# A change to a kernel

A Trainium2 kernel in Tile for eight cores. Each change is traced through the code before it is run; then its result is given, and at the end why.

## The inputs

From the reference program:

~~~python
kernel_name = 'mk_flamingo_gated_d1_seqx_r2_a8a510'
~~~

The reference program's inputs, by name, type and shape, before any split over the cores:

~~~text
x: bfloat16 [2, 2048, 512]
ctx_1024: bfloat16 [2, 154, 512]
g_xattn: bfloat16 [1]
g_ffn: bfloat16 [1]
L0_ffn_gate_w: bfloat16 [8, 512]
L0_ffn_expert_w: bfloat16 [8, 512, 512]
~~~

## The kernel

This version passes the check below.

~~~python
import contextlib
import numpy as np
import ml_dtypes
import concourse.bass as bass
from concourse import mybir
A = mybir.AluOpType
AF = mybir.ActivationFunctionType
AX = mybir.AxisListType
F32 = mybir.dt.float32
BF = mybir.dt.bfloat16
BIG = 1e30
R, T, C = 154, 2048, 512
NCH, W = 32, 64
S = R + NCH - 1
NU = 9
NG, FL = 14, 14
GF0 = [round(g * (S - FL) / (NG - 1)) for g in range(NG)]
RP = 160
EPS = 1e-5
PERM = np.concatenate([np.r_[0:39], np.r_[115:154], np.r_[39:115]])
def input_shard_spec():
    return {"x": ("core_a", None, None), "ctx_1024": ("core_a", None, None)}
def constants():
    k = {}
    k["ident"] = np.eye(128, dtype=np.float32)
    sel = np.zeros((4, 128, 2, NG, 128), np.float32)
    rowi = np.zeros((4, 128, FL), np.float32)
    for q in range(4):
        for g in range(NG):
            for u in range(NU):
                c = 8 * q + u - 1
                m = NU * g + u
                if c < 0:
                    rowi[q, m, :] = -1.0
                    continue
                sel[q, 64 + c, 0, g, m] = 1.0
                sel[q, 32 + (NCH - 1 - c), 1, g, m] = 1.0
                rowi[q, m, :] = GF0[g] + np.arange(FL) - c
    k["sel"] = sel.reshape(4, 128, 2 * NG * 128)
    k["rowi"] = rowi
    kill = np.zeros((64, 1), np.float32)
    kill[[0, 32], 0] = BIG
    k["kill"] = kill
    ones = np.zeros((24, 78), np.float32)
    ones[[3, 7, 11], :] = 1.0
    k["onesel"] = ones
    k["iota"] = np.broadcast_to(np.r_[PERM, -1, -1].astype(np.float32), (128, R + 2)).copy()
    s16 = np.zeros((16, 128), np.float32)
    sr = np.zeros((78, 10, 128), np.float32)
    for e in range(8):
        s16[e, 16 * e:16 * e + 16] = 1.0
        for m in range(10):
            for i in range(16):
                r = 16 * (m % 5) + i
                if r < (78, 76)[m // 5]:
                    sr[r, m, 16 * e + i] = 1.0
    k["sel16"] = s16
    k["selr"] = sr.reshape(78, 1280)
    return k
def kernel(tc, ins, outs):
    nc = tc.nc
    K = constants()
    bfc = lambda a: a.astype(ml_dtypes.bfloat16)
    d_ident = nc.inline_tensor(K["ident"], name="c_ident")
    d_sel = nc.inline_tensor(K["sel"], name="c_sel")
    d_rowi = nc.inline_tensor(K["rowi"], name="c_rowi")
    d_kill = nc.inline_tensor(K["kill"], name="c_kill")
    d_ones = nc.inline_tensor(bfc(K["onesel"]), name="c_ones")
    d_identb = nc.inline_tensor(bfc(K["ident"]), name="c_identb")
    d_iota = nc.inline_tensor(K["iota"], name="c_iota")
    es = contextlib.ExitStack()
    order = contextlib.ExitStack()
    order.enter_context(tc.manual_schedule())
    with es:
        P = es.enter_context(tc.sbuf_pool(name="main", bufs=1))
        pT = es.enter_context(tc.psum_pool(name="pT", bufs=2))
        pD = es.enter_context(tc.psum_pool(name="pD", bufs=3))
        early = contextlib.ExitStack()
        pE = early.enter_context(tc.psum_pool(name="pE", bufs=2))
        E0 = early.enter_context(tc.sbuf_pool(name="early", bufs=1))
        wave = contextlib.ExitStack()
        WV = wave.enter_context(tc.sbuf_pool(name="wave", bufs=1, side="right"))
        late = contextlib.ExitStack()
        L0 = late.enter_context(tc.sbuf_pool(name="late", bufs=1, side="right"))
        x = ins["x"][0]
        ctx = ins["ctx_1024"][0]
        pid = nc.sync.partition_id()
        q = pid % 4
        ORDER = (0, 3, 1, 2)
        xn, xT = {}, {}
        xv = x.rearrange("(n t p) c -> n p t c", p=128, t=4)
        def load_nat(n):
            xn[n] = E0.tile([128, 4, C], BF, name=f"xn{n}")
            for z in range(2):
                nc.sync.dma_start(out=xn[n][:, 2 * z:2 * z + 2, :], in_=xv[n][:, 2 * z:2 * z + 2, :])
        junk = P.tile([128, 512], BF, name="junk")
        nc.vector.memset(junk[:], 0.0)
        identb = P.tile([128, 128], BF, name="identb")
        nc.scalar.dma_start(out=identb[:], in_=d_identb[:])
        cx = [P.tile([78, C], BF, name="cx0"), P.tile([76, C], BF, name="cx1")]
        nc.scalar.dma_start(out=cx[0][0:39, :], in_=ctx[0:39, :])
        nc.scalar.dma_start(out=cx[0][39:78, :], in_=ctx[115:154, :])
        kill = P.tile([64, 1], F32, name="kill")
        nc.scalar.dma_start(out=kill[:], in_=d_kill[:])
        ident = P.tile([128, 128], F32, name="ident")
        ones24 = P.tile([24, 78], BF, name="ones24")
        nc.scalar.dma_start(out=ones24[:], in_=d_ones[:])
        load_nat(0)
        load_nat(3)
        nc.sync.dma_start(out=cx[1][:], in_=ctx[39:115, :])
        nc.sync.dma_start(out=ident[:], in_=d_ident[:])
        load_nat(1)
        load_nat(2)
        for n in (1, 2):
            xT[n] = E0.tile([128, 4, 512], BF, name=f"xT{n}")
            for k in range(4):
                nc.sync.dma_start_transpose(xT[n][:, k, :], x[n * 512:(n + 1) * 512, k * 128:(k + 1) * 128])
        xq = P.tile([128, 4, C], BF, name="xq")
        gw = P.tile([8, C], BF, name="gw")
        def load_q():
            nc.sync.dma_start(out=xq[:], in_=x.rearrange("(q b p) c -> q p b c", q=4, p=128)[bass.ds(q, 1)].rearrange("o p b c -> (o p) b c"))
            nc.sync.dma_start(out=gw[:], in_=ins["L0_ffn_gate_w"][:])
        wv = ins["L0_ffn_expert_w"].rearrange("(z e) d c -> z (e d) c", z=2)
        WTs = [L0.tile([128, 4, 2048], BF, name=f"WT{z}") for z in range(2)]
        wparts = iter([(z, k) for z in range(2) for k in range(4)])
        def load_w():
            z, k = next(wparts)
            nc.sync.dma_start_transpose(WTs[z][:, k, :], wv[z, :, k * 128:(k + 1) * 128])
        warm = P.tile([1, 1], F32, name="warm")
        nc.scalar.activation(warm[:], junk[0:1, 0:1], AF.Sqrt)
        pj = pE.tile([128, 512], F32, name="pj", bufs=1)
        def spin(n, to=None):
            for _ in range(n):
                nc.tensor.matmul((to or pj)[:], junk[:, 0:128], junk[:], start=True, stop=True)
        def transpose_x(n, t, eng):
            if n not in xT:
                xT[n] = E0.tile([128, 4, 512], BF, name=f"xT{n}")
            pt = pE.tile([128, 4, 128], BF, name="ptx")
            for k in range(4):
                nc.tensor.transpose(pt[:, k, :], xn[n][:, t, k * 128:(k + 1) * 128], identb[:])
            eng(xT[n][:, :, t * 128:(t + 1) * 128], pt[:])
            if n == 0 or t < 2:
                spin(1)
        dD = nc.dram_tensor("dD", [2, 4, 170, 512], F32)
        dDv = dD[:].rearrange("h n r c -> (h n) r c")
        big = E0.tile([8, 512], F32, name="big")
        nc.gpsimd.memset(big[:], BIG)
        for r0 in (0, 162):
            nc.gpsimd.dma_start(out=dDv[:, r0:r0 + 8, :].rearrange("a r c -> r a c"),
                                in_=big[:].unsqueeze(1).to_broadcast([8, 8, 512]))
        g2 = P.tile([128, 2], BF, name="g2")
        nc.gpsimd.dma_start(out=g2[:, 0:1], in_=ins["g_xattn"][:].unsqueeze(0).to_broadcast([128, 1]))
        nc.gpsimd.dma_start(out=g2[:, 1:2], in_=ins["g_ffn"][:].unsqueeze(0).to_broadcast([128, 1]))
        DR = WV.tile([128, S + 1, W + 1], F32, name="DR")
        Dk, rt = DR[0:64], DR[64:128]
        NB = 4
        mt = [P.tile([64, W + 1], F32, name=f"mt{i}") for i in range(NB)]
        nc.gpsimd.memset(Dk[:, 0:24, :], BIG)
        nc.gpsimd.memset(Dk[:, 161:S + 1, :], BIG)
        nc.gpsimd.tensor_copy(Dk[:, 0:S, 0:1], kill[:].unsqueeze(2).to_broadcast([64, S, 1]))
        nc.gpsimd.memset(mt[0][:], BIG)
        nc.gpsimd.memset(mt[0][0:1, 1:2], 0.0)
        nc.gpsimd.memset(mt[0][32:33, 1:2], 0.0)
        nc.gpsimd.memset(rt[:, 0, :], BIG)
        ctxTa = P.tile([128, 4, R + 1], BF, name="ctxTa")
        nc.gpsimd.memset(ctxTa[:, :, R:R + 1], 1.0)
        ctxTd = P.tile([128, 4, R], BF, name="ctxTd")
        augA = P.tile([24, R], BF, name="augA")
        augD = P.tile([24, R], BF, name="augD")
        cvs = {}
        def context_sums(b, nr, c0):
            Qc = E0.tile([78, 4], F32, name=f"Qc{b}")
            sq = E0.tile([78, C], BF, name="sq", bufs=2)
            nc.vector.memset(Qc[:], 0.0)
            nc.vector.memset(Qc[:, 1:2], 1.0)
            nc.scalar.activation(sq[0:nr, :], cx[b][:], AF.Square, accum_out=Qc[0:nr, 0:1])
            nc.scalar.activation(sq[0:nr, :], cx[b][:], AF.Copy, accum_out=Qc[0:nr, 2:3])
            cv = E0.tile([78, 24], BF, name=f"cv{b}")
            r1 = E0.tile([78, 4], F32, name=f"r1{b}")
            r2 = E0.tile([78, 4], F32, name=f"r2{b}")
            nc.gpsimd.tensor_copy(cv[:, 0:4], Qc[:])
            nc.gpsimd.tensor_tensor(r1[:], Qc[:], cv[:, 0:4], A.subtract)
            nc.gpsimd.tensor_copy(cv[:, 4:8], cv[:, 0:4])
            nc.gpsimd.tensor_copy(cv[:, 12:16], r1[:])
            nc.gpsimd.tensor_copy(cv[:, 8:12], cv[:, 0:4])
            nc.gpsimd.tensor_tensor(r2[:], r1[:], cv[:, 12:16], A.subtract)
            nc.gpsimd.tensor_copy(cv[:, 16:20], cv[:, 12:16])
            nc.gpsimd.tensor_copy(cv[:, 20:24], r2[:])
            cvs[b] = cv
        def context_t(b, nr, c0):
            pt = pT.tile([128, 4, 128], BF, name="pt", tag="t")
            for k in range(4):
                nc.tensor.transpose(pt[:, k, 0:nr], cx[b][:, k * 128:(k + 1) * 128], identb[0:nr, 0:nr])
            nc.scalar.copy(ctxTa[:, :, c0:c0 + nr], pt[:, :, 0:nr])
            nc.scalar.copy(ctxTd[:, :, c0:c0 + nr], pt[:, :, 0:nr][:, :, ::-1])
        def context_a(b, nr, c0):
            pa = pT.tile([24, 128], BF, name="pa", tag="t")
            nc.tensor.transpose(pa[:, 0:nr], cvs[b][0:nr, :], identb[0:nr, 0:nr])
            nc.scalar.copy(augA[:, c0:c0 + nr], pa[:, 0:nr])
            nc.scalar.copy(augD[:, c0:c0 + nr], pa[:, 0:nr][:, ::-1])
        BL = ((0, 78, 0), (1, 76, 78))
        taug, R2 = {}, {}
        def bn(st, ns, lo, hi):
            for i in range(lo, hi):
                nc.vector.bn_stats(st[:, i, :], xn[ns[i // 4]][:, i % 4, :])
        def act_bn(st, ns, tiles):
            k = len(tiles)
            sm = E0.tile([128, k, 2], F32, name="sm")
            for j, i in enumerate(tiles):
                for v, f in enumerate((AF.Copy, AF.Square)):
                    junk2 = E0.tile([128, C], BF, name="junk2", bufs=2)
                    nc.scalar.activation(junk2[:], xn[ns[i // 4]][:, i % 4, :], f, accum_out=sm[:, j, v:v + 1])
            t = tiles[0]
            sl = st[:, t:t + k, :]
            nc.gpsimd.tensor_scalar(sl[:, :, 1], sm[:, :, 0], 1.0 / C, None, A.mult)
            sq2 = E0.tile([128, k], F32, name="sq2")
            nc.gpsimd.memset(sl[:, :, 5], 0.0)
            nc.gpsimd.tensor_tensor(sq2[:], sl[:, :, 1], sm[:, :, 0], A.mult)
            nc.gpsimd.tensor_copy(sl[:, :, 4], sl[:, :, 1])
            nc.gpsimd.tensor_tensor(sl[:, :, 2], sm[:, :, 1], sq2[:], A.subtract)
        def stats(st, ns, between=None):
            Q = E0.tile([128, 8, 4], F32, name="Q", bufs=2)
            w = [E0.tile([128, 8], F32, name=f"w{i}", bufs=2) for i in range(5)]
            me, mo = st[:, :, 1], st[:, :, 4]
            nc.vector.tensor_tensor(w[1][:], me, mo, A.subtract)
            nc.vector.tensor_tensor(w[2][:], st[:, :, 2], st[:, :, 5], A.add)
            nc.vector.tensor_tensor(w[0][:], me, mo, A.add)
            nc.vector.scalar_tensor_tensor(w[1][:], w[1][:], 0.25, w[1][:], A.mult, A.mult)
            nc.vector.tensor_scalar(w[2][:], w[2][:], 1.0 / C, EPS, A.mult, A.add)
            nc.vector.tensor_scalar(Q[:, :, 2], w[0][:], -0.5, None, A.mult)
            nc.vector.tensor_tensor(w[2][:], w[2][:], w[1][:], A.add)
            nc.scalar.activation(w[4][:], w[2][:], AF.Sqrt)
            if between:
                between()
            nc.vector.tensor_scalar(w[1][:], w[2][:], -EPS, -256.0, A.add, A.mult)
            nc.vector.reciprocal(w[3][:], w[4][:])
            nc.vector.tensor_scalar(Q[:, :, 0], w[4][:], -0.5, None, A.mult)
            nc.vector.tensor_scalar(Q[:, :, 3], w[3][:], -2.0, None, A.mult)
            nc.vector.tensor_tensor(Q[:, :, 1], w[1][:], w[3][:], A.mult)
            V = E0.tile([128, 8, 24], BF, name="V", bufs=2)
            e1 = E0.tile([128, 8, 4], F32, name="e1", bufs=2)
            nc.vector.tensor_copy(V[:, :, 0:4], Q[:])
            nc.vector.tensor_tensor(e1[:], Q[:], V[:, :, 0:4], A.subtract)
            nc.vector.tensor_copy(V[:, :, 4:8], e1[:])
            nc.vector.tensor_tensor(V[:, :, 8:12], e1[:], V[:, :, 4:8], A.subtract)
            nc.vector.tensor_copy(V[:, :, 12:20], V[:, :, 0:8])
            nc.vector.tensor_copy(V[:, :, 20:24], V[:, :, 0:4])
            return Q, V
        def scale_rows(n):
            pr = pT.tile([78, 512], F32, name="pr", tag="t")
            nc.tensor.matmul(pr[:], ones24[:], taug[n][:], start=True, stop=True)
            return pr
        def keep_scale(n, pr):
            R2[n] = E0.tile([78, 512], F32, name=f"R2{n}")
            nc.scalar.copy(R2[n][:], pr[:])
        def rows_of(V, ns):
            for i, n in enumerate(ns):
                pv = pE.tile([24, 512], BF, name="pv", tag="ptx")
                for t in range(4):
                    nc.tensor.transpose(pv[:, t * 128:(t + 1) * 128], V[:, 4 * i + t, :], identb[:])
                taug[n] = E0.tile([24, 512], BF, name=f"taug{n}")
                (nc.vector.tensor_copy if n in (3, 1) else nc.scalar.copy)(taug[n][:], pv[:])
        def dots(b, h, n):
            _, nr, c0 = BL[b]
            cT = ctxTd if h == 0 else ctxTa
            m = n if h == 0 else 3 - n
            rv = (lambda ap: ap) if h == 0 else (lambda ap: ap[:, ::-1])
            pd = pD.tile([78, 512], F32, name="pd", tag="d")
            for k in range(4):
                nc.tensor.matmul(pd[0:nr, :], cT[:, k, c0:c0 + nr], rv(xT[m][:, k, :]), start=(k == 0), stop=False)
            return pd
        def dist(jobs, vec, pds=None):
            def front(i):
                b, h, n = jobs[i]
                _, nr, c0 = BL[b]
                au = augD if h == 0 else augA
                m = n if h == 0 else 3 - n
                rv = (lambda ap: ap) if h == 0 else (lambda ap: ap[:, ::-1])
                pd = pds[i] if pds else dots(b, h, n)
                if vec:
                    keep_scale(m, scale_rows(m))
                nc.tensor.matmul(pd[0:nr, :], au[:, c0:c0 + nr], rv(taug[m][:]), start=False, stop=True)
                dq = E0.tile([78, 512], F32, name="dq", bufs=3)
                if vec:
                    nc.vector.scalar_tensor_tensor(dq[0:nr, :], pd[0:nr, :], 0.0, rv(R2[m][0:nr, :]), A.min, A.mult)
                else:
                    dn = E0.tile([78, 512], F32, name="dn", bufs=3)
                    nc.scalar.activation(dn[0:nr, :], pd[0:nr, :], AF.Relu, scale=-1.0)
                    nc.gpsimd.tensor_tensor(dq[0:nr, :], dn[0:nr, :], rv(R2[m][0:nr, :]), A.mult)
                return dq
            def back(i, dq):
                b, h, n = jobs[i]
                nr = BL[b][1]
                de = E0.tile([78, 512], F32, name="de", bufs=3)
                nc.scalar.activation(de[0:nr, :], dq[0:nr, :], AF.Sqrt, scale=1.0 if vec else -1.0)
                if b == 0:
                    nc.scalar.dma_start(out=dD[h, n, 123:162, :], in_=de[39:78, :])
                    nc.scalar.dma_start(out=dD[h, n, 8:47, :], in_=de[0:39, :])
                else:
                    nc.scalar.dma_start(out=dD[h, n, 47:123, :], in_=de[0:76, :])
                if i % 2 == 1:
                    for g in range(2):
                        fetch(g, n, *((0, 39) if b == 0 else (39, 77)))
                    load_q() if b == 0 and n == 0 else load_w()
            q = []
            for i in range(len(jobs)):
                q.append(front(i))
                if i >= 1:
                    back(i - 1, q[i - 1])
            back(len(jobs) - 1, q[-1])
        def fetch(h, n, a, b):
            off = ((h * 4 + n) * 170 + 161 - a) * 512
            src = bass.AP(dD, off, [[512 + W, 8], [-512, b - a], [1, W]])
            l0 = 32 * h + 8 * n
            nc.sync.dma_start(out=Dk[l0:l0 + 8, 8 * n + a:8 * n + b, 1:W + 1], in_=src)
        rot = [31] + list(range(31))
        def step(s):
            m = mt[s % NB]
            nc.vector.tensor_tensor_scan(rt[:, s + 1, :], m[:], Dk[:, s, :], BIG, A.min, A.add)
            if s + 1 < S:
                m1 = mt[(s + 1) % NB]
                nc.vector.stream_shuffle(m1[:, 0:1], rt[:, s + 1, W:W + 1], rot)
                nc.vector.tensor_tensor(m1[:, 1:W + 1], rt[:, s + 1, 0:W], rt[:, s + 1, 1:W + 1], A.min)
            nc.vector.tensor_tensor(Dk[32:64, s, 0:W], rt[32:64, s + 1, 0:W], rt[32:64, s, 0:W], A.min)
            if s == 0:
                nc.vector.memset(Dk[32:33, 0, 0:1], 0.0)
        sts = [E0.tile([128, 8, 6], F32, name=f"st{i}") for i in range(2)]
        spin(8)
        context_sums(*BL[0])
        context_t(*BL[0])
        for t in range(4):
            transpose_x(0, t, nc.scalar.copy)
        bn(sts[0], (0, 3), 0, 8)
        transpose_x(3, 0, nc.scalar.copy)
        transpose_x(3, 1, nc.scalar.copy)
        context_a(*BL[0])
        def rest():
            for t in (2, 3):
                transpose_x(3, t, nc.vector.tensor_copy)
        Q0, V0 = stats(sts[0], (0, 3), rest)
        d0 = dots(0, 0, 0)
        d1 = dots(0, 1, 0)
        act_bn(sts[1], (1, 2), (0, 1))
        rows_of(V0, (0, 3))
        bn(sts[1], (1, 2), 2, 3)
        dist([(0, 0, 0), (0, 1, 0)], True, (d0, d1))
        act_bn(sts[1], (1, 2), (7,))
        bn(sts[1], (1, 2), 3, 7)
        context_sums(*BL[1])
        d0 = dots(0, 0, 1)
        d1 = dots(0, 1, 1)
        spin(3)
        Q1, V1 = stats(sts[1], (1, 2))
        step(0)
        context_t(*BL[1])
        rows_of(V1, (1, 2))
        step(1)
        dist([(0, 0, 1), (0, 1, 1)], True, (d0, d1))
        context_a(*BL[1])
        dist([(0, h, n) for n in (2, 3) for h in range(2)] + [(1, h, n) for n in range(4) for h in range(2)], False)
        load_w()
        for a, b in ((77, 115), (115, 161)):
            for n in range(4):
                for h in range(2):
                    fetch(h, n, a, b)
        d16 = nc.inline_tensor(bfc(K["sel16"]), name="c_sel16")
        dsr = nc.inline_tensor(bfc(K["selr"]), name="c_selr")
        sel16 = P.tile([16, 128], BF, name="sel16")
        nc.sync.dma_start(out=sel16[:], in_=d16[:])
        selr = P.tile([78, 10, 128], BF, name="selr")
        nc.sync.dma_start(out=selr[:], in_=dsr[:].rearrange("p (m c) -> p m c", m=10))
        early.close()
        X0 = es.enter_context(tc.sbuf_pool(name="products", bufs=1))
        pS = es.enter_context(tc.psum_pool(name="pS", bufs=1))
        pj = pS.tile([128, 512], F32, name="pj2")
        th = P.tile([128, 2], F32, name="th")
        nc.scalar.activation(th[:], g2[:], AF.Tanh)
        xqT = P.tile([128, 4, 512], BF, name="xqT")
        for b in range(4):
            pt = pT.tile([128, 4, 128], BF, name="ptq", tag="t")
            for k in range(4):
                nc.tensor.transpose(pt[:, k, :], xq[:, b, k * 128:(k + 1) * 128], identb[:])
            nc.scalar.copy(xqT[:, :, b * 128:(b + 1) * 128], pt[:])
        gT = P.tile([128, 4, 8], BF, name="gT")
        pg = pT.tile([128, 4, 8], BF, name="pg", tag="t")
        for k in range(4):
            nc.tensor.transpose(pg[:, k, :], gw[:, k * 128:(k + 1) * 128], identb[0:8, 0:8])
        nc.scalar.copy(gT[:], pg[:])
        mhalf = P.tile([128, 1], F32, name="mhalf")
        nc.gpsimd.memset(mhalf[:], -0.5)
        onesb = P.tile([128, 128], BF, name="onesb")
        nc.gpsimd.memset(onesb[:], 1.0)
        psg = pT.tile([128, 8], F32, name="psg", tag="t")
        for k in range(4):
            nc.tensor.matmul(psg[:], onesb[:], gT[:, k, :], start=(k == 0), stop=(k == 3))
        SG = P.tile([128, 8], F32, name="SG")
        nc.scalar.copy(SG[:], psg[:])
        iota = P.tile([128, R + 2], F32, name="iota")
        nc.gpsimd.dma_start(out=iota[:], in_=d_iota[:])
        XG = P.tile([128, 4, 8], F32, name="XG")
        px = pT.tile([128, 4, 8], F32, name="px", tag="t")
        for b in range(4):
            for k in range(4):
                nc.tensor.matmul(px[:, b, :], xqT[:, k, b * 128:(b + 1) * 128], gT[:, k, :], start=(k == 0), stop=(k == 3))
        nc.scalar.copy(XG[:], px[:])
        blocks = ((0, 78, 0), (1, 77, 78))
        CWd = nc.dram_tensor("CWd", [8, RP, C], BF)
        zero = L0.tile([3, 8, C], BF, name="zero")
        nc.gpsimd.memset(zero[:], 0.0)
        nc.gpsimd.dma_start(out=CWd[:, 78:80, :].rearrange("e i c -> i e c"), in_=zero[0:2])
        nc.gpsimd.dma_start(out=CWd[:, 157:160, :].rearrange("e i c -> i e c"), in_=zero[:])
        CG = [P.tile([nr, 16], BF, name=f"CG{b}") for b, nr, _ in blocks]
        tscale = P.tile([128, 1], F32, name="tscale")
        nc.gpsimd.memset(tscale[64:128, :], 1.0)
        nc.gpsimd.tensor_copy(tscale[0:76, :], th[0:76, 0:1])
        for b, nr, c0 in blocks:
            ts = th[0:nr, 0:1] if b == 0 else tscale[0:nr, :]
            pc = pT.tile([nr, 8], F32, name="pc", tag="t")
            for k in range(4):
                nc.tensor.matmul(pc[:], ctxTa[:, k, c0:c0 + nr], gT[:, k, :], start=(k == 0), stop=(k == 3))
            cg = P.tile([nr, 8], F32, name=f"cgf{b}")
            nc.scalar.mul(cg[:], pc[:], ts)
            nc.gpsimd.tensor_copy(CG[b][:, 0:8], cg[:])
            nc.gpsimd.tensor_tensor(CG[b][:, 8:16], cg[:], CG[b][:, 0:8], A.subtract)
        CWp = X0.tile([128, 10, 512], BF, name="CWp")
        XW = X0.tile([128, 4, 8, 512], BF, name="XW")
        for z in range(2):
            WT = WTs[z]
            for b, nr, c0 in blocks:
                ts = th[0:nr, 0:1] if b == 0 else tscale[0:nr, :]
                cwt = L0.tile([nr, 4, 512], BF, name=f"cwt{b}")
                for e in range(4):
                    pw = pD.tile([nr, 512], F32, name="pw", tag="d")
                    for k in range(4):
                        nc.tensor.matmul(pw[:], ctxTa[:, k, c0:c0 + nr], WT[:, k, e * 512:(e + 1) * 512], start=(k == 0), stop=(k == 3))
                    nc.scalar.mul(cwt[:, e, :], pw[:], ts)
                nc.gpsimd.dma_start(out=CWd[4 * z:4 * z + 4, 80 * b:80 * b + nr, :].rearrange("e i c -> i e c"), in_=cwt[:])
            for b in range(4):
                for e in range(4):
                    pw = pD.tile([128, 512], F32, name="pw", tag="d")
                    for k in range(4):
                        nc.tensor.matmul(pw[:], xqT[:, k, b * 128:(b + 1) * 128], WT[:, k, e * 512:(e + 1) * 512], start=(k == 0), stop=(k == 3))
                    nc.scalar.copy(XW[:, b, 4 * z + e, :], pw[:])
        for e in range(8):
            nc.gpsimd.dma_start(out=CWp[16 * e:16 * e + 16, :, :], in_=CWd[e].rearrange("(m i) c -> i m c", i=16))
        SW16 = P.tile([16, C], BF, name="SW16")
        nc.gpsimd.memset(SW16[0:8, :], 0.0)
        nc.gpsimd.dma_start(out=SW16[8:16, :], in_=CWd[:, 156, :])
        late.close()
        nc.scalar.activation(warm[:], th[0:1, 0:1], AF.Exp)
        for t in range(2, S):
            step(t)
        SR = es.enter_context(tc.sbuf_pool(name="search", bufs=1))
        sel = SR.tile([128, 2, NG, 128], F32, name="sel")
        nc.sync.dma_start(out=sel[:], in_=d_sel[bass.ds(q, 1), :, :].rearrange("o p (a g m) -> (o p) a g m", a=2, g=NG))
        rowi = P.tile([128, FL], F32, name="rowi")
        nc.sync.dma_start(out=rowi[:], in_=d_rowi[bass.ds(q, 1), :, :].rearrange("o p f -> (o p) f"))
        FH = FL // 2
        pH = wave.enter_context(tc.psum_pool(name="pH", bufs=1))
        H = [pH.tile([128, FH, W], F32, name=f"H{j}") for j in range(2)]
        jobs = []
        for g in range(NG):
            for j in range(2):
                f = GF0[g] + FH * j
                jobs.append((max(f + FH - 1, S - 1 - f), g, j, f))
        jobs.sort()
        cnt = [0, 0]
        for _, g, j, f in jobs:
            cnt[j] += 1
            nrev = DR[:, S - f - FH:S - f, 0:W][:, ::-1, ::-1]
            nc.tensor.matmul(H[j][:], sel[:, 0, g, :], DR[:, f + 1:f + 1 + FH, 1:W + 1], start=(cnt[j] == 1), stop=False)
            nc.tensor.matmul(H[j][:], sel[:, 1, g, :], nrev, start=False, stop=(cnt[j] == NG))
        hm = SR.tile([128, 2, W], F32, name="hm")
        for j in range(2):
            nc.vector.tensor_reduce(hm[:, j, :], H[j][:].rearrange("p f k -> p k f"), AX.X, A.min)
        hmin = SR.tile([128, W], F32, name="hmin")
        nc.vector.tensor_tensor(hmin[:], hm[:, 0, :], hm[:, 1, :], A.min)
        NM = NG * NU
        spin(4)
        p1 = pT.tile([W, 128], F32, name="p1", tag="t")
        nc.tensor.transpose(p1[:], hmin[:], ident[:])
        Eq = SR.tile([128, FL, W], BF, name="Eq")
        for j in range(2):
            nc.vector.tensor_tensor(Eq[:, FH * j:FH * j + FH], H[j][:], hmin[:].unsqueeze(1).to_broadcast([128, FH, W]), A.is_equal)
        nc.vector.tensor_tensor(Eq[:], Eq[:], rowi[:].unsqueeze(2).to_broadcast([128, FL, W]), A.mult)
        hx = SR.tile([128, W], F32, name="hx")
        nc.vector.tensor_reduce(hx[:], Eq[:].rearrange("p f k -> p k f"), AX.X, A.max)
        spin(8)
        p3 = pT.tile([W, 128], F32, name="p3", tag="t")
        nc.tensor.transpose(p3[:], hx[:], ident[:])
        spin(14)
        best = SR.tile([W, NU], F32, name="best")
        gu = lambda t: t[:, 0:NM].rearrange("p (g u) -> p g u", g=NG)
        nc.vector.tensor_reduce(best[:], gu(p1).rearrange("p g u -> p u g"), AX.X, A.min)
        win = SR.tile([W, NG, NU], F32, name="win")
        nc.vector.tensor_tensor(win[:], gu(p1), best[:].unsqueeze(1).to_broadcast([W, NG, NU]), A.is_equal)
        nc.vector.tensor_tensor(win[:], win[:], gu(p3), A.mult)
        hi = P.tile([W, NU], F32, name="hi")
        nc.vector.tensor_reduce(hi[:], win[:].rearrange("p g u -> p u g"), AX.X, A.max)
        sh = P.tile([W, NU], F32, name="sh")
        nc.vector.stream_shuffle(sh[:], hi[:], rot)
        lo = P.tile([W, NU], F32, name="lo")
        nc.vector.scalar_tensor_tensor(lo[:, 1:NU], sh[:, 1:NU], 1.0, hi[:, 1:NU], A.add, A.min)
        sx = P.tile([W, NU], F32, name="sx")
        nc.vector.tensor_copy(sx[0:1, 1:NU], sh[32:33, 0:NU - 1])
        nc.vector.tensor_copy(sx[32:33, 1:NU], sh[0:1, 1:NU])
        for k in (0, 32):
            nc.vector.scalar_tensor_tensor(lo[k:k + 1, 1:NU], sx[k:k + 1, 1:NU], 1.0, hi[k:k + 1, 1:NU], A.add, A.min)
        hl = P.tile([128, 2, 4], F32, name="hl")
        for m in range(2):
            for n, v in enumerate((hi, lo)):
                (nc.vector.tensor_copy if n else nc.scalar.copy)(
                    hl[W * m:W * m + W, n, :], v[:, 1:NU].rearrange("k (b m) -> k m b", m=2)[:, m, :])
        wave.close()
        TL = es.enter_context(tc.sbuf_pool(name="tail", bufs=3, side="right"))
        xout = TL.tile([128, 4, C], BF, name="xout", bufs=1)
        every = TL.tile([128, 4, 8, C], BF, name="every", bufs=1)
        pR = es.enter_context(tc.psum_pool(name="pR", bufs=2))
        D = [dict() for _ in range(4)]
        def path(b):
            ge = TL.tile([128, R + 2], BF, name="ge")
            M = TL.tile([128, R + 2], BF, name="M")
            nc.vector.tensor_scalar(ge[:], iota[:], hl[:, 1, b:b + 1], None, A.is_ge)
            nc.vector.scalar_tensor_tensor(M[:], iota[:], hl[:, 0, b:b + 1], ge[:], A.is_le, A.mult)
            pm = pT.tile([78, 2, 128], BF, name="pm", tag="t")
            for h in range(2):
                nc.tensor.transpose(pm[:, h, :], M[:, 78 * h:78 * h + 78], identb[:])
            Pn = TL.tile([78, 2, 128], BF, name="Pn", bufs=4)
            nc.scalar.copy(Pn[:], pm[:])
            D[b]["Pn"] = Pn
        def spread(b):
            Pn = D[b]["Pn"]
            Pr = TL.tile([128, 10, 128], BF, name="Pr")
            for m0, m1 in ((0, 4), (4, 8), (8, 10)):
                pr = pR.tile([128, 4, 128], F32, name="prr", tag="r")
                for m in range(m0, m1):
                    nc.tensor.matmul(pr[:, m - m0, :], selr[:, m, :], Pn[:, m // 5, :], start=True, stop=True)
                nc.scalar.copy(Pr[:, m0:m1, :], pr[:, 0:m1 - m0, :])
            D[b]["Pr"] = Pr
        def attend(b):
            Pn = D[b]["Pn"]
            pe = pD.tile([128, 512], F32, name="pe", tag="d")
            nc.tensor.matmul(pe[:], Pn[:, 0, :], cx[0][:], start=True, stop=False)
            nc.tensor.matmul(pe[:], Pn[0:76, 1, :], cx[1][:], start=False, stop=True)
            pl = pT.tile([128, 8], F32, name="pl", tag="t")
            nc.tensor.matmul(pl[:], ident[:], XG[:, b, :], start=True, stop=False)
            for v in range(2):
                nc.tensor.matmul(pl[:], Pn[:, 0, :], CG[0][:, 8 * v:8 * v + 8], start=False, stop=False)
                nc.tensor.matmul(pl[:], Pn[0:76, 1, :], CG[1][0:76, 8 * v:8 * v + 8], start=False, stop=(v == 1))
            y = TL.tile([128, 512], F32, name="y", bufs=4)
            nc.vector.scalar_tensor_tensor(y[:], pe[:], th[:, 0:1], xq[:, b, :], A.mult, A.add)
            bs = TL.tile([128, 6], F32, name="bs")
            nc.vector.bn_stats(bs[:], y[:])
            mv = TL.tile([128, 2], F32, name="mv")
            nc.vector.bn_aggr(mv[:], bs[:])
            ve = TL.tile([128, 1], F32, name="ve")
            nc.vector.tensor_scalar(ve[:], mv[:, 1:2], EPS, None, A.add)
            rs = TL.tile([128, 1], F32, name="rs")
            nc.gpsimd.tensor_tensor(rs[:], ve[:], mhalf[:], A.pow)
            nm = TL.tile([128, 1], F32, name="nm")
            nc.vector.tensor_scalar(nm[:], mv[:, 0:1], -1.0, None, A.mult)
            lg = TL.tile([128, 8], F32, name="lg")
            nc.vector.scalar_tensor_tensor(lg[:], SG[:], nm[:], pl[:], A.mult, A.add)
            top = TL.tile([128, 8], F32, name="top")
            nc.vector.max(top[:], lg[:])
            D[b].update(y=y, rs=rs, lg=lg, top=top, nm=nm)
        def route_a(b):
            d = D[b]
            nb = TL.tile([128, 1], F32, name="nb")
            nc.vector.scalar_tensor_tensor(nb[:], d["top"][:, 0:1], -1.0, d["rs"][:], A.mult, A.mult)
            ex = TL.tile([128, 8], F32, name="ex")
            nc.scalar.activation(ex[:], d["lg"][:], AF.Exp, bias=nb[:], scale=d["rs"][:])
            d["ex"] = ex
        def route_b(b):
            d = D[b]
            mx = TL.tile([128, 8], F32, name="mx")
            den = TL.tile([128, 1], F32, name="den")
            nc.vector.scalar_tensor_tensor(mx[:], d["lg"][:], d["top"][:, 1:2], d["ex"][:], A.is_ge, A.mult, accum_out=den[:])
            rd = TL.tile([128, 1], F32, name="rd")
            nc.vector.reciprocal(rd[:], den[:])
            rg = TL.tile([128, 1], F32, name="rg")
            nc.vector.scalar_tensor_tensor(rg[:], d["rs"][:], th[:, 1:2], rd[:], A.mult, A.mult)
            ae = TL.tile([128, 8], F32, name="ae")
            nc.vector.tensor_scalar(ae[:], mx[:], rg[:], None, A.mult)
            a16 = TL.tile([128, 16], BF, name="a16")
            nc.vector.tensor_copy(a16[:, 0:8], ae[:])
            nc.vector.tensor_scalar(a16[:, 8:16], ae[:], d["nm"][:], None, A.mult)
            pa = pT.tile([16, 128], BF, name="pa16", tag="t")
            nc.tensor.transpose(pa[:], a16[:], identb[:])
            aT = TL.tile([16, 128], BF, name="aT")
            nc.scalar.copy(aT[:], pa[:])
            pr = pT.tile([128, 128], F32, name="par", tag="t")
            nc.tensor.matmul(pr[:], sel16[:], aT[:], start=True, stop=True)
            Ar = TL.tile([128, 128], BF, name="Ar")
            nc.scalar.copy(Ar[:], pr[:])
            Dg = TL.tile([128, 8, 128], BF, name="Dg")
            aeb = TL.tile([128, 8], BF, name="aeb")
            nc.gpsimd.tensor_copy(aeb[:], ae[:])
            nc.gpsimd.tensor_tensor(Dg[:, 4:8, :], identb[:].unsqueeze(1).to_broadcast([128, 4, 128]),
                                    aeb[:, 4:8].unsqueeze(2).to_broadcast([128, 4, 128]), A.mult)
            for e in range(4):
                nc.scalar.mul(Dg[:, e, :], identb[:], ae[:, e:e + 1])
            d.update(aT=aT, Ar=Ar, Dg=Dg)
        def route_c(b):
            d = D[b]
            Pp = TL.tile([128, 10, 128], BF, name="Pp")
            nc.vector.tensor_tensor(Pp[:], d["Pr"][:], d["Ar"][:].unsqueeze(1).to_broadcast([128, 10, 128]), A.mult)
            d["Pp"] = Pp
        def mix_x(b):
            d = D[b]
            po = pD.tile([128, 512], F32, name="po", tag="d")
            for e in range(8):
                nc.tensor.matmul(po[:], d["Dg"][:, e, :], XW[:, b, e, :], start=(e == 0), stop=False)
            d["po"] = po
        def mix_c(b):
            d = D[b]
            nc.tensor.matmul(d["po"][:], d["aT"][:], SW16[:], start=False, stop=False)
            for m in range(10):
                nc.tensor.matmul(d["po"][:], d["Pp"][:, m, :], CWp[:, m, :], start=False, stop=(m == 9))
        def add(b):
            nc.vector.tensor_tensor(xout[:, b, :], D[b]["po"][:], D[b]["y"][:], A.add)
        for f, b in ((path, 0), (path, 1), (attend, 0), (spread, 0), (route_a, 0), (path, 2), (path, 3), (route_b, 0),
                     (attend, 1), (spread, 1), (route_a, 1), (route_c, 0), (mix_x, 0), (route_b, 1),
                     (attend, 2), (spread, 2), (route_a, 2), (mix_c, 0), (route_c, 1), (mix_x, 1), (route_b, 2),
                     (add, 0), (attend, 3), (spread, 3), (route_a, 3), (mix_c, 1), (route_c, 2), (mix_x, 2), (route_b, 3),
                     (add, 1), (mix_c, 2), (route_c, 3), (mix_x, 3), (add, 2), (mix_c, 3), (add, 3)):
            f(b)
        order.close()
        with tc.collective(replica_groups=[list(range(8))], shared_outs=[every[:, b] for b in range(4)], sems=4) as cc:
            for b in range(4):
                cc.remote_dma_broadcast_einops(every[:, b], xout[:, b, :], remote_sem=cc.sems[b], repeat="R p f -> S p R f")
            for b in range(4):
                cc.wait_inc(cc.sems[b], 16, acquire=[every[:, b]])
        for b in range(4):
            for n in range(2):
                ov = outs[0][n].rearrange("(q b p) c -> b p q c", q=4, p=128)
                nc.sync.dma_start(out=ov[b], in_=every[:, b, 4 * n:4 * n + 4, :])
~~~

## The check

Each version is built for the chip and then run in the instruction-level simulator with its race detector on. The run must end, and the outputs must be finite and agree with the reference within bounds. A version can fail by a data race, a semaphore race, a deadlock, NaN or inf, wrong values, a read of memory that it has not written, or a refusal by the build. The simulator fills memory that was never written with NaN and refuses most reads of bytes that still belong to an earlier tile. Tile gives a tile its slot at its first write; tiles of one tag take their slots in the order in which the code first writes them, while other ready work may be reordered; a deadlock over slots is found when the kernel is built.

## Change 1, to the kernel above

~~~diff
--- before.py
+++ after.py
@@ -294,20 +294,34 @@
                 de = E0.tile([78, 512], F32, name="de", bufs=3)
                 nc.scalar.activation(de[0:nr, :], dq[0:nr, :], AF.Sqrt, scale=1.0 if vec else -1.0)
                 if b == 0:
-                    nc.scalar.dma_start(out=dD[h, n, 123:162, :], in_=de[39:78, :])
-                    nc.scalar.dma_start(out=dD[h, n, 8:47, :], in_=de[0:39, :])
+                    nc.sync.dma_start(out=dD[h, n, 123:162, :], in_=de[39:78, :])
+                    nc.sync.dma_start(out=dD[h, n, 8:47, :], in_=de[0:39, :])
                 else:
-                    nc.scalar.dma_start(out=dD[h, n, 47:123, :], in_=de[0:76, :])
+                    nc.sync.dma_start(out=dD[h, n, 47:123, :], in_=de[0:76, :])
                 if i % 2 == 1:
-                    for g in range(2):
-                        fetch(g, n, *((0, 39) if b == 0 else (39, 77)))
-                    load_q() if b == 0 and n == 0 else load_w()
+                    if b == 0 and n == 0:
+                        fetch_pair(0, 0)
+                        load_q()
+                    elif b == 0 and n == 1:
+                        fetch_pair(0, 1)
+                        load_w()
+                    else:
+                        if waiting:
+                            fetch_pair(*waiting.pop())
+                            load_w()
+                        waiting.append((b, n))
+            waiting = []
+            def fetch_pair(b, n):
+                for g in range(2):
+                    fetch(g, n, *((0, 39) if b == 0 else (39, 77)))
             q = []
             for i in range(len(jobs)):
                 q.append(front(i))
                 if i >= 1:
                     back(i - 1, q[i - 1])
             back(len(jobs) - 1, q[-1])
+            for w in waiting:
+                fetch_pair(*w)
         def fetch(h, n, a, b):
             off = ((h * 4 + n) * 170 + 161 - a) * 512
             src = bass.AP(dD, off, [[512 + W, 8], [-512, b - a], [1, W]])
@@ -358,6 +372,7 @@
         dist([(0, 0, 1), (0, 1, 1)], True, (d0, d1))
         context_a(*BL[1])
         dist([(0, h, n) for n in (2, 3) for h in range(2)] + [(1, h, n) for n in range(4) for h in range(2)], False)
+        load_w()
         load_w()
         for a, b in ((77, 115), (115, 161)):
             for n in range(4):
~~~

### Trace

1. Hunk by hunk.
   - Hunk 1a: the three stores of `de` into `dD` move from `nc.scalar.dma_start` to `nc.sync.dma_start`. They touch tag `de` (3 slots) and DRAM `dD`.
   - Hunk 1b: on odd `i`, the fetches go through `fetch_pair`, with the weight loads called beside it. For jobs other than (0, n=0) and (0, n=1) they lag one pair through the list `waiting`. They touch `Dk`, `dD`, `WTs` and the iterator `wparts`.
   - Hunk 1c: `waiting` and `fetch_pair` are defined in `dist`, with a flush after the last `back`.
   - Hunk 2: one more `load_w()` follows the third `dist`.

2. Names. `back` uses `fetch_pair` and `waiting` as closure names. Both are bound in `dist` before `for i in range(len(jobs))` runs. `fetch` is defined after `dist` in the kernel body but before any call to `dist`. `load_q` reads the kernel's `q`, not the local list `q = []`, because `load_q` is defined outside `dist`. `back` mutates `waiting` without rebinding it, so no unbound local arises.

3. Does `next(wparts)` run out, or leave a weight slice unwritten? There are 2 × 4 = 8 items. The first `dist` (n=0) calls `load_q` only, giving 0. The second (b=0, n=1) gives 1. The third has 12 jobs, so 6 pairs: (0,2), (0,3), (1,0), (1,1), (1,2), (1,3). The first finds `waiting` empty and loads nothing; the other five load one each, reaching 6. The two trailing calls reach 8. Every `WTs[z][:, k, :]` is written before the product loop, and `StopIteration` is never raised.

4. Are all fetches still made, once each?
   - Pair (0,2): appended.
   - Pair (0,3): pops (0,2), fetches n=2 with (0,39), appends (0,3).
   - Pair (1,0): pops (0,3).
   - Pair (1,1): pops (1,0), fetching (39,77) for n=0.
   - Pair (1,3): pops (1,2) and appends (1,3).
   - The flush `for w in waiting` fetches (1,3), and `fetch_pair` does not alter the list.

   With (0,0) and (0,1) fetched directly, all eight pairs appear. The range is chosen from the popped `b`, not from the current job, because `fetch_pair(b, n)` has its own parameters.

5. Does each fetch read `dD` rows already written in program order? For a=0, b=39 the rows start at 161, step down to 123, and 0..7 is added: 123..168. Rows 123:162 come from `de[39:78]` and 162:170 from the BIG fill. For a=39, b=77 the rows are 85..129. These need 47:123 from b=1 and 123:162 from b=0. Job pair (1,n) comes after (0,n) for every n, and the fetch of (1,n) is now later still. The tail (77,115) reads rows 47..91. (115,161) reads 1..53, with rows 0..7 from the first BIG fill. Both follow the flush. No read precedes its writer.

6. Stores and fetches now share the SP queue. Can a fetch read `dD` before the store lands? The Trainium skill's page on DMA bandwidth and descriptors warns that two DMAs through one engine or queue are unordered, and that only the completion semaphore at its full count orders them. So queue order would not close this. What matters is whether a wait is made. `dD` is a `nc.dram_tensor` accessed under Tile, whose tracker records RAW through access history and treats DMA completions as processors separate from the sequencers. A DMA issued from SP is therefore not observed as complete merely because SP issued it. A printed pattern of the same shape exists on another queue: `CWd` is stored and read back, both from `nc.gpsimd`. For `dD` the store is a tracked write and the hand-built `bass.AP(dD, off, ...)` is a tracked read of the same handle. The dependency needs the store's completion, so SP waits before issuing the fetch.

7. Does the in-order SP queue close a cycle? Order is fixed by `tc.manual_schedule()`. Around a middle trip, i=5 (pair (1,0)), SP holds: stores of job 4, stores of job 5, fetches of (0,3), one transpose. The job 5 stores wait for its ScalarE `Sqrt`. That activation waits for `dq` and for the `de` slot of job 2, freed by job 2's stores, earlier on SP. The fetches wait for stores of (0,3) (jobs 2 and 3), all earlier.
   - First trips: the fetches of (0,0) wait for stores of jobs 0 and 1, just issued. `load_q` writes `xq` and `gw`, which have no earlier user.
   - Last trip: the flush waits for the stores of jobs 10 and 11, again earlier.

   Each wait points backward in program order, so no cycle exists, with 3 `de` slots or fewer.

8. The scan steps. `step(0)` and `step(1)` are issued between the first and second `dist`. They read `Dk` rows 0 and 1. Block n=0 got rows 0..38 from `fetch_pair(0, 0)` in the first `dist`, unchanged. Blocks n=1..3 start at rows 8, 16 and 24, and rows 0..23 hold BIG. The second `dist` fetches n=1 from row 8, so it does not disturb rows 0 and 1. `step(t)` for t ≥ 2 follows all fetches. Each delayed fetch writes the same partitions `32 * h + 8 * n` and rows as before, and no step lies within the delay.

9. WAW in `Dk`. The n=3 tail reaches row 24+160=184, over the `memset(Dk[:, 161:S + 1, :], BIG)` on GpSimd. That memset precedes in program order and is tracked, so the fetch lands last. Distinct fetches touch disjoint (partition, row) rectangles: 0..38, 39..76, 77..114, 115..160 per block. Reordering them cannot change a value.

10. Legality of the moved stores. They are fp32 to fp32, so the move to HWDGE involves no cast; ScalarE was HWDGE already. Descriptors number at most 76 rows, far below 65,535 per engine. Source partitions 39:78 step by one in dim 0. No DMA touches PSUM.

11. Transposes. All `dma_start_transpose` calls are issued from `nc.sync`, before and after, so there remains one transposing stream; ordinary stores beside it need nothing by the skill's DMA rules. The remote broadcast comes long after, following products that need every transpose's result.

12. Tile lifetimes. `early.close()` releases `E0` after the flush and tail fetches. The last reads of `de` are the SP stores, already issued. The pool `products` may reuse those bytes only after tracked releases, which include DMA accessors. No tile or PSUM bank was added, so space is unchanged.

13. Weighing. Counts close at 8 loads and 8 fetch pairs, waits all point backward, and values are unaffected by the delay. The riskiest new access is the fetch of `dD` behind a store on the same SP queue. It is closed by `src = bass.AP(dD, off, ...)` on the tracked handle, whose RAW dependency takes the store's completion semaphore. The forecast is a pass, with a small remainder for a race there.

Verdict before the run: it passes the check (chance of passing: 91 in 100).

### Result

The version passed the check.

## Why change 1 passed

A near version read memory that it had not written, or went out of bounds:

~~~text
concourse.bass_interp.WorkerFailure: Worker process crashed during simulation: 1 (exit code 1), 2 (exit code 1), 3 (exit code 1), 4 (exit code 1), 5 (exit code 1), 6 (exit code 1), 7 (exit code 1), 8 (exit code 1)
Worker 1 raised ValueError: de_370: access pattern [[19968, 2], [9984, 2], [1, 9984]] at element offset 0, with 4-byte elements, spans bytes [0, 79872) of each partition, counted from the tensor's first byte there, but the tensor's bytes there are [0, 2048). On trn2 a run past the end does not wrap into the next partition: it lands on whatever is allocated after the tensor in the same one. Keep the access inside the tensor, or allocate one tensor that covers the whole range
[cut]
~~~

From that version to this one:

~~~diff
--- before.py
+++ after.py
@@ -295,6 +295,6 @@
                 nc.scalar.activation(de[0:nr, :], dq[0:nr, :], AF.Sqrt, scale=1.0 if vec else -1.0)
                 if b == 0:
-                    dst = bass.AP(dD, ((h * 4 + n) * 170 + 8) * 512, [[115 * 512, 2], [512, 39], [1, 512]])
-                    nc.sync.dma_start(out=dst, in_=de[:].rearrange("(a p) c -> a p c", a=2))
+                    nc.sync.dma_start(out=dD[h, n, 123:162, :], in_=de[39:78, :])
+                    nc.sync.dma_start(out=dD[h, n, 8:47, :], in_=de[0:39, :])
                 else:
                     nc.sync.dma_start(out=dD[h, n, 47:123, :], in_=de[0:76, :])
@@ -373,4 +373,5 @@
         context_a(*BL[1])
         dist([(0, h, n) for n in (2, 3) for h in range(2)] + [(1, h, n) for n in range(4) for h in range(2)], False)
+        load_w()
         load_w()
         for a, b in ((77, 115), (115, 161)):
~~~

The lag could most easily have broken in the count of weight loads. In the third `dist` the first of six pairs finds `waiting` empty, so only five pairs call `load_w()`. With one from pair (0, 1) that makes six, and the two trailing calls reach the eight items of `wparts`. The flush `for w in waiting:` fetches pair (1, 3), so all eight pairs reach `Dk`. Each fetch follows the stores of its `dD` rows, and under Tile the tracked read waits for those stores to complete; sharing `nc.sync` would not order them, by the skill's DMA page.

The stores keep SBUF partitions in dim 0: `de[39:78, :]` and `de[0:39, :]`. The near version sent `de[:].rearrange("(a p) c -> a p c", a=2)` instead. Its first dimension `a` steps 39 × 512 = 19968 elements, and its second dimension `p` steps 512 elements, one whole partition each time. The message shows the 39 rows inside as [9984, 2] and [1, 9984], a span of 19968 × 4 = 79872 bytes in a partition where the tensor holds 2048. The rule is in the message and in the skill's SBUF and DMA pages: only dim 0 picks partitions.

The near version also had a single trailing `load_w()`, seven in all, leaving `WTs[1][:, 3, :]` unwritten; not run that far, since `de_370` stopped it first.

The trace in hindsight. Steps 3 and 4 decided the lag: 0 + 1 + 5 + 2 = 8 loads and eight fetch pairs recount correctly, as do the row ranges of step 5 (123..168, 85..129, 47..91, 1..53) and row 184 in step 9. Step 10 named the point the near version broke, that the source steps partitions in dim 0. Steps 6, 7 and 12 rest partly on Tile's behaviour, its tracking of the hand-built `bass.AP(dD, off, ...)` and of releases, rather than on printed lines. The pass settles for the simulator the doubts over a `dD` race, a cycle on SP and slot reuse of `de`; no chip run is shown.

To carry over. When stores and fetches are regrouped with a one-pair lag, count every consumer of a shared iterator and the flush. When an SBUF-side DMA is split or merged, check that only dim 0 of its access pattern moves across partitions.
